# A change to a kernel

A Trainium2 kernel in Tile for eight cores. Each change is traced through the code before it is run; then its result is given, and at the end why.

## The inputs

From the reference program:

~~~python
kernel_name = 'mk_flamingo_gated_d1_seqx_r2_1efce2'
~~~

The reference program's inputs, by name, type and shape, before any split over the cores:

~~~text
x: bfloat16 [16, 100, 512]
ctx_1024: bfloat16 [16, 722, 512]
g_xattn: bfloat16 [1]
g_ffn: bfloat16 [1]
L0_xattn_w_sim: bfloat16 [1536]
L0_xattn_b_sim: bfloat16 [1]
L0_xattn_W_qv: bfloat16 [2048, 512]
L0_xattn_b_qv: bfloat16 [512]
L0_ffn_q_w: bfloat16 [512, 512]
L0_ffn_q_b: bfloat16 [512]
L0_ffn_k_w: bfloat16 [512, 256]
L0_ffn_k_b: bfloat16 [256]
L0_ffn_v_w: bfloat16 [512, 256]
L0_ffn_v_b: bfloat16 [256]
L0_ffn_o_w: bfloat16 [512, 512]
L0_ffn_o_b: bfloat16 [512]
L0_ffn_router_w: bfloat16 [512, 8]
L0_ffn_router_b: bfloat16 [8]
L0_ffn_w1: bfloat16 [8, 512, 1024]
L0_ffn_b1: bfloat16 [8, 1024]
L0_ffn_w2: bfloat16 [8, 1024, 512]
L0_ffn_b2: bfloat16 [8, 512]
~~~

## The kernel

This version passes the check below.

~~~python
import concourse.bass as bass
import concourse.tile as tile
from concourse import mybir
from concourse.kernels.custom_comms.operand import get_peer_info
from concourse.libnrt import ArmIdentity
BF = mybir.dt.bfloat16
F32 = mybir.dt.float32
AF = mybir.ActivationFunctionType
ALU = mybir.AluOpType
AX = mybir.AxisListType
ET_ = mybir.EngineType
CORES = ("core_a", "core_b", "hbm")
T = 100
L = 722
NE = 8
SOLO = 2
def input_shard_spec():
    return {"x": (CORES, None, None), "ctx_1024": (CORES, None, None)}
def kernel(tc, ins, outs):
    nc = tc.nc
    out = outs[0]
    V, S, G, P = nc.vector, nc.scalar, nc.gpsimd, nc.tensor
    D = nc.sync.dma_start
    with tc.sbuf_pool(name="sb", bufs=1) as sb, tc.psum_pool(name="ps", bufs=1) as psp:
        def t(name, shape, dt=BF):
            return sb.tile(shape, dt, name=name)
        def bank(name, shape, dt=F32):
            return psp.tile(shape, dt, name=name, tag="w", bufs=8)
        def pair(name, shape, dt=BF):
            return [t(f"{name}{b}", shape, dt) for b in range(2)]
        def row2(ap):
            return ap.rearrange("(o c) -> o c", o=1)
        ones = t("ones", [128, 512])
        V.memset(ones[:], 1.0)
        ident = t("ident", [128, 128])
        identf = t("identf", [128, 128], F32)
        mhalf = t("mhalf", [128, 1], F32)
        lastrow = t("lastrow", [T + 1, T])
        xid = t("xid", [T + 1, T])
        QBO, KBO, VBO, RBO, LW = 0, 512, 1024, 1280, 1288
        line = t("line", [128, LW])
        vaug = pair("vaug", [T, 16, 17])
        lom = t("lom", [128, 1], F32)
        pidx = t("pidx", [128, 1], mybir.dt.int32)
        E, En = pair("E", [T, L]), pair("En", [T, 768])
        x_sb = [t(f"x{b}", [T + 1, 512]) for b in range(2)]
        wline, spread = t("wline", [128, 1024]), t("spread", [128, T])
        rows = t("rows", [4, 128])
        grow = t("grow", [1, 4])
        ctx_sb = [t(f"ctx{b}", [128, 6, 512]) for b in range(2)]
        wqv = sb.tile([128, 16, 512], BF, name="wqv", tag="big")
        def load_ctx(b):
            main = ins["ctx_1024"][b, 0:640, :].rearrange("(p t) d -> p t d", t=5)
            for lo, hi in ((0, 2), (2, 4), (4, 5)):
                D(out=ctx_sb[b][:, lo:hi, :], in_=main[:, lo:hi, :])
            D(out=ctx_sb[b][0:82, 5, :], in_=ins["ctx_1024"][b, 640:722, :])
        def load_w(i):
            D(out=wqv[:, 4 * i:4 * i + 4, :], in_=ins["L0_xattn_W_qv"][512 * i:512 * i + 512, :].rearrange("(k p) n -> p k n", p=128))
        D(out=x_sb[0][0:T, :], in_=ins["x"][0])
        S.dma_start(out=wline[96:128, :], in_=row2(ins["L0_xattn_w_sim"][512:1536]).to_broadcast([32, 1024]))
        G.memset(wline[0:96, :], 0.0)
        V.memset(spread[:], 0.0)
        V.memset(spread[96:128, :], 0.03125)
        S.dma_start(out=grow[:, 0:1], in_=row2(ins["g_xattn"]))
        S.dma_start(out=grow[:, 1:2], in_=row2(ins["g_ffn"]))
        load_ctx(0)
        D(out=x_sb[1][0:T, :], in_=ins["x"][1])
        load_w(0)
        load_ctx(1)
        load_w(1)
        kwc = t("kwc", [128, 4, 256])
        D(out=kwc[:], in_=ins["L0_ffn_k_w"].rearrange("(k p) n -> p k n", p=128))
        qw = t("qw", [128, 4, 512])
        D(out=qw[:], in_=ins["L0_ffn_q_w"].rearrange("(k p) n -> p k n", p=128))
        load_w(2)
        load_w(3)
        vw = t("vw", [128, 4, 256])
        ow = t("ow", [128, 2, 512])
        rw = t("rw", [128, 4, 8])
        rows2 = t("rows2", [68, 128])
        b2_sb = t("b2_sb", [8, 512])
        def load_small():
            for u in range(2):
                D(out=line[0:1, QBO:QBO + 512].rearrange("o (h u c) -> o h u c", u=2, c=16)[:, :, u, :],
                  in_=ins["L0_ffn_q_b"].rearrange("(o h c) -> o h c", o=1, c=32)[:, :, 0:16])
                D(out=line[0:1, KBO:KBO + 512].rearrange("o (h u c) -> o h u c", u=2, c=16)[:, :, u, :],
                  in_=ins["L0_ffn_k_b"].rearrange("(o h c) -> o h c", o=1, c=16))
            D(out=vw[:], in_=ins["L0_ffn_v_w"].rearrange("(k p) n -> p k n", p=128))
            D(out=line[0:1, VBO:VBO + 256], in_=row2(ins["L0_ffn_v_b"]))
            D(out=ow[:], in_=ins["L0_ffn_o_w"][0:256, :].rearrange("(k p) n -> p k n", p=128))
            D(out=rw[:], in_=ins["L0_ffn_router_w"].rearrange("(k p) n -> p k n", p=128))
            D(out=line[0:1, RBO:RBO + 8], in_=row2(ins["L0_ffn_router_b"]))
            D(out=rows2[0:4, :], in_=ins["L0_ffn_o_b"].rearrange("(r c) -> r c", c=128))
            D(out=rows2[4:68, :], in_=ins["L0_ffn_b1"].rearrange("e (r c) -> (e r) c", c=128))
            D(out=b2_sb[:], in_=ins["L0_ffn_b2"][:, :])
        def load_expert(e, nm):
            w1 = sb.tile([128, 4, 1024], BF, name=f"w1_{nm}", tag="w1", bufs=5)
            D(out=w1[:], in_=ins["L0_ffn_w1"][e].rearrange("(k p) n -> p k n", p=128))
            w2 = sb.tile([128, 8, 512], BF, name=f"w2_{nm}", tag="w2", bufs=5)
            D(out=w2[:], in_=ins["L0_ffn_w2"][e].rearrange("(k p) n -> p k n", p=128))
            return w1, w2
        OB, B1 = 0, 4
        colsb = t("colsb", [128, 4])
        cols2 = t("cols2", [128, 68], F32)
        tg = t("tg", [128, 4], F32)
        def junk(n):
            for _ in range(n):
                pj = bank("junk", [128, 512])
                P.matmul(pj[:], lhsT=ones[:, 0:128], rhs=ones[:, 0:512], start=True, stop=True)
        def ln_stats(src, nm):
            st = t(f"st_{nm}", [T, 6], F32)
            mv = t(f"mv_{nm}", [T, 2], F32)
            V.bn_stats(out=st[:], in_=src)
            V.bn_aggr(out=mv[:], in_=st[:])
            rs = t(f"rs_{nm}", [T, 1], F32)
            V.tensor_scalar(out=rs[:], in0=mv[:, 1:2], scalar1=1e-5, scalar2=None, op0=ALU.add)
            G.tensor_tensor(out=rs[:], in0=rs[:], in1=mhalf[0:T, :], op=ALU.pow)
            return mv, rs
        encT, encST, encG, hqT, ehqT, ehcT, hsT = (pair(n, [128, 4, T]) for n in ("encT", "encST", "encG", "hqT", "ehqT", "ehcT", "hsT"))
        enc = pair("enc", [T, 512])
        encS = [sb.tile([T, 512], BF, name=f"encS{b}", tag=f"rowA{b}") for b in range(2)]
        eu = [sb.tile([T, 512], BF, name=f"eu{b}", tag=f"rowB{b}") for b in range(2)]
        ctxT = pair("ctxT", [128, 4, L])
        nm, m, rinv, r = (pair(n, [T, 1], F32) for n in ("nm", "m", "rinv", "r"))
        nmh, rsum = pair("nmh", [T, 2], F32), pair("rsum", [T, 2], F32)
        ET = pair("ET", [128, 6, T])
        sims = [[None] * 2 for _ in range(2)]
        ys, x2s, bases, hss, lnx, pw, phs, phcs, pcs = ([None] * 2 for _ in range(9))
        rb = pair("rb", [T, 128], F32)
        ecol = pair("ecol", [T, 1])
        def w_bcast():
            for i in range(2):
                pw[i] = bank(f"pw{i}", [T, 512])
                P.matmul(pw[i][:], lhsT=spread[:], rhs=wline[:, (1 - i) * 512:(2 - i) * 512], start=True, stop=True)
        def stats_x(b):
            lnx[b] = ln_stats(x_sb[b][0:T, :], f"x{b}")
        def do_eu(b):
            V.scalar_tensor_tensor(out=eu[b][:], in0=x_sb[b][0:T, :], scalar=lnx[b][0][:, 0:1], in1=pw[0][:], op0=ALU.subtract, op1=ALU.mult)
        def do_encS(b):
            V.scalar_tensor_tensor(out=encS[b][:], in0=eu[b][:], scalar=lnx[b][1][:], in1=pw[1][:], op0=ALU.mult, op1=ALU.add)
        def do_enc(b):
            mv, rs = lnx[b]
            V.tensor_scalar(out=enc[b][:], in0=x_sb[b][0:T, :], scalar1=mv[:, 0:1], scalar2=rs[:], op0=ALU.subtract, op1=ALU.mult)
        def row_tr(src, dst, nm_):
            pt = bank(nm_, [128, 4, T], BF)
            for k in range(4):
                P.transpose(pt[:, k, :], src[:, k * 128:(k + 1) * 128], ident[0:T, 0:T])
            S.copy(out=dst[:], in_=pt[:])
            return pt
        def enc_gate(b):
            V.tensor_scalar(out=encG[b][:], in0=encT[b][:], scalar1=tg[:, 0:1], scalar2=None, op0=ALU.mult)
        def ctx_tr(b, q):
            pc = bank(f"ctxp{b}_{q}", [128, 4, 256], BF)
            for tt in (2 * q, 2 * q + 1):
                n = 128 if tt < 5 else 82
                o = (tt % 2) * 128
                for k in range(4):
                    P.transpose(pc[:, k, o:o + n], ctx_sb[b][0:n, tt, k * 128:(k + 1) * 128], ident[0:n, 0:n])
            return pc
        def ctx_ev(b, q, pc, op, k0, k1):
            wdt = 256 if q < 2 else 210
            op(out=ctxT[b][:, k0:k1, q * 256:q * 256 + wdt], in_=pc[:, k0:k1, 0:wdt])
        def sim_mm(b, h):
            sims[b][h] = bank(f"sim{b}{h}", [T, 361])
            for k in range(4):
                P.matmul(sims[b][h][:], lhsT=encST[b][:, k, :], rhs=ctxT[b][:, k, h * 361:(h + 1) * 361], start=k == 0, stop=k == 3)
            V.tensor_reduce(out=nmh[b][:, h:h + 1], in_=sims[b][h][:], axis=AX.X, op=ALU.max, negate=True)
        def soft(b):
            V.tensor_tensor(out=nm[b][:], in0=nmh[b][:, 0:1], in1=nmh[b][:, 1:2], op=ALU.min)
            for u in range(2):
                S.activation(out=E[b][:, u * 361:(u + 1) * 361], in_=sims[b][u][:], func=AF.Exp, bias=nm[b][:], accum_out=rsum[b][:, u:u + 1])
        def soft2(b):
            V.tensor_tensor(out=rinv[b][:], in0=rsum[b][:, 0:1], in1=rsum[b][:, 1:2], op=ALU.add)
            V.reciprocal(out=rinv[b][:], in_=rinv[b][:])
            V.tensor_scalar(out=En[b][:, 0:L], in0=E[b][:], scalar1=rinv[b][:], scalar2=None, op0=ALU.mult)
        def et_mm(b):
            pe = bank(f"ETp{b}", [128, 6, T], BF)
            for tt in range(6):
                P.transpose(pe[:, tt, :], En[b][:, tt * 128:tt * 128 + 128], ident[0:T, 0:T])
            V.tensor_copy(out=ET[b][:, 0:3, :], in_=pe[:, 0:3, :])
            S.copy(out=ET[b][:, 3:6, :], in_=pe[:, 3:6, :])
        def hq_mm(b):
            ph = bank(f"hqp{b}", [128, 4, T])
            for k in range(4):
                for tt in range(6):
                    n = 128 if tt < 5 else 82
                    P.matmul(ph[:, k, :], lhsT=ctx_sb[b][0:n, tt, k * 128:(k + 1) * 128], rhs=ET[b][0:n, tt, :], start=tt == 0, stop=tt == 5)
            S.activation(out=hqT[b][:], in_=ph[:], func=AF.Copy, scale=tg[:, 0:1])
            V.tensor_tensor(out=ehqT[b][:], in0=ph[:], in1=encG[b][:], op=ALU.mult)
        def r_mm(b):
            pr = bank(f"rt{b}", [T, 1])
            for k in range(4):
                P.matmul(pr[:], lhsT=encT[b][:, k, :], rhs=colsb[:, k:k + 1], start=k == 0, stop=k == 3)
            V.tensor_scalar(out=m[b][:], in0=nm[b][:], scalar1=-1.0, scalar2=tg[0:T, 2:3], op0=ALU.mult, op1=ALU.add)
            V.tensor_tensor(out=r[b][:], in0=pr[:], in1=m[b][:], op=ALU.add)
            G.tensor_copy(out=rb[b][:], in_=r[b][:].to_broadcast([T, 128]))
        def prow_mm(b):
            prow = bank(f"rrow{b}", [128, T])
            P.matmul(prow[:], lhsT=rb[b][:], rhs=identf[0:T, 0:T], start=True, stop=True)
            nR = t(f"nR{b}", [128, 1], F32)
            V.tensor_reduce(out=nR[:], in_=prow[:], axis=AX.X, op=ALU.max, negate=True)
            S.activation(out=ecol[b][:], in_=r[b][:], func=AF.Exp, bias=nR[0:T, :])
        def hc_mm(b):
            phc = bank(f"hcp{b}", [128, 5])
            for k in range(4):
                P.matmul(phc[:, k:k + 1], lhsT=enc[b][:, k * 128:(k + 1) * 128], rhs=ecol[b][:], start=True, stop=True)
            P.matmul(phc[:, 4:5], lhsT=ones[0:T, 0:128], rhs=ecol[b][:], start=True, stop=True)
            rS = t(f"rS{b}", [128, 1], F32)
            V.reciprocal(out=rS[:], in_=phc[:, 4:5])
            hc = t(f"hc{b}", [128, 4], F32)
            V.tensor_scalar(out=hc[:], in0=phc[:, 0:4], scalar1=rS[:], scalar2=None, op0=ALU.mult)
            G.tensor_tensor(out=ehcT[b][:], in0=encG[b][:], in1=hc[:].unsqueeze(2).to_broadcast([128, 4, T]), op=ALU.mult)
        def y_part(b, part, kidx, stop=False, ks=range(4)):
            for k in ks:
                P.matmul(ys[b][:], lhsT=part[b][:, k, :], rhs=wqv[:, kidx + k, :], start=False, stop=stop and k == 3)
        def y_begin(b):
            ys[b] = bank(f"y{b}", [T, 512])
            P.matmul(ys[b][:], lhsT=xid[:], rhs=x_sb[b][:], start=True, stop=False)
            y_part(b, encG, 0)
        def x2_ln(b):
            mv, rs = ln_stats(ys[b][:], f"y{b}")
            hs = sb.tile([T, 512], BF, name=f"hs{b}", tag=f"rowB{b}")
            for u in range(2):
                c = slice(u * 256, u * 256 + 256)
                V.tensor_scalar(out=hs[:, c], in0=ys[b][:, c], scalar1=mv[:, 0:1], scalar2=rs[:], op0=ALU.subtract, op1=ALU.mult)
            x2s[b], hss[b] = (mv, rs), hs
        def base_coef(b):
            mv, rs = x2s[b]
            ab = t(f"ab{b}", [T, 2], F32)
            G.tensor_tensor(out=ab[:, 1:2], in0=rs[:], in1=tg[0:T, 1:2], op=ALU.mult)
            G.tensor_scalar(out=ab[:, 0:1], in0=ab[:, 1:2], scalar1=1.0, scalar2=None, op0=ALU.add)
            G.tensor_tensor(out=ab[:, 1:2], in0=ab[:, 1:2], in1=mv[:, 0:1], op=ALU.mult)
            G.tensor_scalar(out=ab[:, 1:2], in0=ab[:, 1:2], scalar1=-1.0, scalar2=None, op0=ALU.mult)
            x2s[b] = ab
        def base_op(b):
            ab = x2s[b]
            base = t(f"base{b}", [T, 512], F32)
            S.activation(out=base[:], in_=ys[b][:], func=AF.Identity, scale=ab[:, 0:1], bias=ab[:, 1:2])
            bases[b] = base
        qd = qw[:].rearrange("p k (h u c) -> p k h u c", u=2, c=16)
        kd = t("kd", [128, 4, 16, 2, 16])
        QT, KT, mT = pair("QT", [128, 4, T]), pair("KT", [128, 4, T]), t("mT", [128, 4, 2, T])
        aoT = pair("aoT", [128, 2, T])
        nm16 = pair("nm16_", [T, 4, 4])
        psts, EA, aon = ([[None] * 4 for _ in range(2)] for _ in range(3))
        def dup():
            for u in range(2):
                if u:
                    G.tensor_copy(out=qd[:, :, :, 1, :], in_=qd[:, :, :, 0, :])
                G.tensor_copy(out=kd[:, :, :, u, :], in_=kwc[:].rearrange("p k (h c) -> p k h c", c=16))
        def hs_tr(b):
            pt = bank(f"hsp{b}", [128, 4, T], BF)
            for k in range(4):
                P.transpose(pt[:, k, :], hss[b][:, k * 128:(k + 1) * 128], ident[0:T, 0:T])
            S.copy(out=hsT[b][:], in_=pt[:])
        def q_mm(b):
            pq = bank(f"pq{b}", [128, 4, T])
            for tt in range(4):
                P.matmul(pq[:, tt], lhsT=line[:, QBO + tt * 128:QBO + (tt + 1) * 128], rhs=ones[:, 0:T], start=True, stop=False)
                for k in range(4):
                    P.matmul(pq[:, tt], lhsT=qd[:, k, 4 * tt:4 * tt + 4].rearrange("p h u c -> p (h u c)"), rhs=hsT[b][:, k, :], start=False, stop=k == 3)
            qhi = t(f"qhi{b}", [128, 4, T])
            S.copy(out=qhi[:], in_=pq[:])
            V.scalar_tensor_tensor(out=QT[b][:], in0=qhi[:], scalar=lom[:], in1=pq[:], op0=ALU.mult, op1=ALU.add)
        def k_mm(b):
            pk = bank(f"pk{b}", [128, 4, T])
            for tt in range(4):
                P.matmul(pk[:, tt], lhsT=line[:, KBO + tt * 128:KBO + (tt + 1) * 128], rhs=ones[:, 0:T], start=True, stop=False)
                for k in range(4):
                    P.matmul(pk[:, tt], lhsT=kd[:, k, 4 * tt:4 * tt + 4].rearrange("p h u c -> p (h u c)"), rhs=hsT[b][:, k, :], start=False, stop=k == 3)
            S.copy(out=KT[b][:], in_=pk[:])
        def v_mm(b):
            pv = bank(f"pv{b}", [T, 256])
            P.matmul(pv[:], lhsT=ones[:, 0:T], rhs=line[:, VBO:VBO + 256], start=True, stop=False)
            for k in range(4):
                P.matmul(pv[:], lhsT=hsT[b][:, k, :], rhs=vw[:, k, :], start=False, stop=k == 3)
            S.copy(out=vaug[b][:, :, 0:16], in_=pv[:].rearrange("p (h c) -> p h c", c=16))
        def s_mm(b, a):
            psn = bank(f"S{b}{a}", [T, 4, T])
            for tt in range(4):
                P.matmul(psn[:, tt, :], lhsT=QT[b][32 * a:32 * a + 32, tt, :], rhs=KT[b][32 * a:32 * a + 32, tt, :], start=True, stop=True)
            V.tensor_reduce(out=nm16[b][:, a, :], in_=psn[:], axis=AX.X, op=ALU.max, negate=True)
        def st_mm(b, a):
            pst = bank(f"ST{b}{a}", [T, 4, T])
            psts[b][a] = pst
            for tt in range(4):
                P.matmul(pst[:, tt, :], lhsT=KT[b][32 * a:32 * a + 32, tt, :], rhs=QT[b][32 * a:32 * a + 32, tt, :], start=tt == 0, stop=False, skip_group_check=True)
        last_exp = [None]
        def mx_mm(b, a):
            pst = psts[b][a]
            for tt in range(4):
                P.matmul(pst[:, tt, :], lhsT=nm16[b][:, a, tt:tt + 1].to_broadcast([T, T]), rhs=ident[0:T, 0:T], start=False, stop=tt == 3, skip_group_check=True)
            EA[b][a] = t(f"EA{b}{a}", [T, 4, T])
            last_exp[0] = S.activation(out=EA[b][a][:], in_=pst[:], func=AF.Exp, scale=0.25)
        def av_mm(b):
            pao = bank(f"ao{b}", [T, 16, 17])
            for a in range(4):
                for tt in range(4):
                    h = 4 * tt + a
                    P.matmul(pao[:, h, :], lhsT=EA[b][a][:, tt, :], rhs=vaug[b][:, h, :], start=True, stop=True)
            rec = t(f"rec{b}", [T, 16], F32)
            V.reciprocal(out=rec[:], in_=pao[:, :, 16])
            aon[b] = t(f"aon{b}", [T, 256])
            V.tensor_tensor(out=aon[b][:].rearrange("p (h c) -> p h c", c=16), in0=pao[:, :, 0:16], in1=rec[:].unsqueeze(2).to_broadcast([T, 16, 16]), op=ALU.mult)
        def ao_tr(b):
            pa = bank(f"aoTp{b}", [128, 2, T], BF)
            for k in range(2):
                P.transpose(pa[:, k, :], aon[b][:, k * 128:(k + 1) * 128], ident[0:T, 0:T])
            V.tensor_copy(out=aoT[b][:], in_=pa[:])
        def pm_mm(b):
            for hf in range(2):
                pm = bank(f"pm{b}{hf}", [128, 2, T])
                for u in range(2):
                    tt = 2 * hf + u
                    for k in range(2):
                        P.matmul(pm[:, u], lhsT=ow[:, k, tt * 128:(tt + 1) * 128], rhs=aoT[b][:, k, :], start=k == 0, stop=k == 1)
                for u in range(2):
                    tt = 2 * hf + u
                    if hf == 0:
                        S.activation(out=mT[:, tt, b, :], in_=pm[:, u], func=AF.Identity, bias=cols2[:, OB + tt:OB + tt + 1])
                    else:
                        V.tensor_scalar(out=mT[:, tt, b, :], in0=pm[:, u], scalar1=cols2[:, OB + tt:OB + tt + 1], scalar2=None, op0=ALU.add)
        comb = pair("comb", [T, 8])
        cb = t("cb", [128, 8, 2, T])
        combT = pair("combT", [8, T])
        def router(b):
            pl = bank(f"pl{b}", [T, 8])
            P.matmul(pl[:], lhsT=ones[:, 0:T], rhs=line[:, RBO:RBO + 8], start=True, stop=False)
            for k in range(4):
                P.matmul(pl[:], lhsT=mT[:, k, b, :], rhs=rw[:, k, :], start=False, stop=k == 3)
            top, ex, msk, den = (t(f"{n}{b}", [T, 8], F32) for n in ("top", "ex", "msk", "den"))
            zs, sm, hm = (t(f"{n}{b}", [T, 1], F32) for n in ("zs", "sm", "hm"))
            V.max(out=top[:], in_=pl[:])
            V.tensor_scalar(out=hm[:], in0=top[:, 0:1], scalar1=-0.5, scalar2=None, op0=ALU.mult)
            S.activation(out=ex[:], in_=pl[:], func=AF.Tanh, scale=0.5, bias=hm[:])
            V.tensor_scalar(out=den[:], in0=ex[:], scalar1=-1.0, scalar2=1.0, op0=ALU.mult, op1=ALU.add)
            V.reciprocal(out=den[:], in_=den[:])
            V.scalar_tensor_tensor(out=ex[:], in0=ex[:], scalar=1.0, in1=den[:], op0=ALU.add, op1=ALU.mult, accum_out=zs[:])
            V.scalar_tensor_tensor(out=msk[:], in0=pl[:], scalar=top[:, 1:2], in1=ex[:], op0=ALU.is_ge, op1=ALU.mult, accum_out=sm[:])
            V.scalar_tensor_tensor(out=sm[:], in0=zs[:], scalar=1e-8, in1=sm[:], op0=ALU.mult, op1=ALU.add)
            V.reciprocal(out=sm[:], in_=sm[:])
            V.tensor_scalar(out=comb[b][:], in0=msk[:], scalar1=sm[:], scalar2=None, op0=ALU.mult)
        def cb_mm(b, e0):
            pcb = bank(f"pcb{b}{e0}", [128, 4, T])
            for u in range(4):
                P.matmul(pcb[:, u, :], lhsT=comb[b][:, e0 + u:e0 + u + 1].to_broadcast([T, 128]), rhs=ident[0:T, 0:T], start=True, stop=True)
            V.tensor_copy(out=cb[:, e0:e0 + 4, b, :], in_=pcb[:])
        def combt_mm(b):
            pct = bank(f"pct{b}", [8, T], BF)
            P.transpose(pct[:], comb[b][:], ident[0:T, 0:T])
            V.tensor_copy(out=combT[b][:], in_=pct[:])
        accs = {}
        begun = [False, False]
        def acc_mm(b, dt_, lhsT, rhs, stop):
            P.matmul(accs[b][:, dt_ * T:(dt_ + 1) * T], lhsT=lhsT, rhs=rhs, start=not begun[b], stop=stop, skip_group_check=True)
            begun[b] = True
        def b2_mm(b):
            for dt_ in range(4):
                acc_mm(b, dt_, b2_sb[:, dt_ * 128:(dt_ + 1) * 128], combT[b][:], False)
        pend = []
        def drain_one(last=()):
            w2, f, hw, bs = pend.pop(0)
            for b in bs:
                for dt_ in range(4):
                    acc_mm(b, dt_, w2[:, f, dt_ * 128:(dt_ + 1) * 128], hw[:, b - bs[0], :], b in last)
        def h1_mm(nm_, w1, e, f, bs):
            nb = len(bs)
            p1 = bank(f"h{nm_}_{f}", [128, nb, T])
            for k in range(4):
                P.matmul(p1[:], lhsT=w1[:, k, f * 128:(f + 1) * 128], rhs=mT[:, k, bs[0]:bs[0] + nb, :], start=k == 0, stop=k == 3)
            g1 = sb.tile([128, 2, T], BF, name=f"g{nm_}_{f}", tag="g1", bufs=12)
            if True:
                S.activation(out=g1[:, 0:nb, :], in_=p1[:], func=AF.Gelu, bias=cols2[:, B1 + e * 8 + f:B1 + e * 8 + f + 1])
            return g1
        def hw_op(nm_, w2, e, f, bs, g1):
            nb = len(bs)
            hw = sb.tile([128, 2, T], BF, name=f"hw{nm_}_{f}", tag="hw", bufs=12)
            V.tensor_tensor(out=hw[:, 0:nb, :], in0=g1[:, 0:nb, :], in1=cb[:, e, bs[0]:bs[0] + nb, :], op=ALU.mult)
            pend.append((w2, f, hw, bs))
        mine = [None] * 2
        def finish(b):
            moA, moB = t(f"moA{b}", [128, 2, T]), t(f"moB{b}", [128, 2, T])
            V.tensor_copy(out=moA[:].rearrange("p a t -> p (a t)"), in_=accs[b][:, 0:200])
            S.copy(out=moB[:].rearrange("p a t -> p (a t)"), in_=accs[b][:, 200:400])
            po = bank(f"po{b}", [T, 512], BF)
            mine[b] = sb.tile([T, 512], BF, name=f"mine{b}", tag=f"rowA{b}")
            for k in range(4):
                P.transpose(po[:, k * 128:(k + 1) * 128], (moA, moB)[k // 2][:, k % 2, :], ident[:])
            V.scalar_tensor_tensor(out=mine[b][:], in0=po[:], scalar=tg[0:T, 3:4], in1=bases[b][:], op0=ALU.mult, op1=ALU.add)
        with tc.manual_schedule(engines={ET_.PE, ET_.Pool, ET_.DVE, ET_.Activation}):
            V.memset(ident[:], 0.0)
            V.memset(identf[:], 0.0)
            V.memset(mhalf[:], -0.5)
            for idt in (ident, identf):
                G.affine_select(out=idt[:], in_=idt[:], compare_op=ALU.not_equal, fill=1.0, base=0,
                                pattern=[[-1, 128]], channel_multiplier=1)
            G.dma_start(out=grow[:, 2:3], in_=row2(ins["L0_xattn_b_sim"]))
            for b in range(2):
                G.dma_start(out=x_sb[b][T:T + 1, :], in_=row2(ins["L0_xattn_b_qv"]))
            junk(4)
            w_bcast()
            stats_x(0)
            do_eu(0)
            do_encS(0)
            c0 = ctx_tr(0, 0)
            ctx_ev(0, 0, c0, S.copy, 0, 4)
            c1 = ctx_tr(0, 1)
            do_enc(0)
            pg = bank("gp", [128, 3])
            P.matmul(pg[:], lhsT=ones[0:1, 0:128], rhs=grow[:, 0:3], start=True, stop=True)
            S.activation(out=tg[:, 0:2], in_=pg[:, 0:2], func=AF.Tanh)
            S.copy(out=tg[:, 2:3], in_=pg[:, 2:3])
            row_tr(encS[0], encST[0], "encSp0")
            ctx_ev(0, 1, c1, V.tensor_copy, 0, 4)
            c2 = ctx_tr(0, 2)
            ctx_ev(0, 2, c2, V.tensor_copy, 0, 2)
            ctx_ev(0, 2, c2, S.copy, 2, 4)
            pe0 = row_tr(enc[0], encT[0], "encp0")
            S.activation(out=encG[0][:], in_=pe0[:], func=AF.Copy, scale=tg[:, 0:1])
            G.dma_start(out=rows[:], in_=ins["L0_xattn_w_sim"][0:512].rearrange("(r c) -> r c", c=128))
            G.memset(lastrow[:], 0.0)
            G.affine_select(out=lastrow[:], in_=lastrow[:], compare_op=ALU.is_gt, fill=1.0, base=T, pattern=[[0, T]], channel_multiplier=-1)
            G.tensor_scalar(out=lastrow[:], in0=lastrow[:], scalar1=tg[0:T + 1, 0:1], scalar2=None, op0=ALU.mult)
            G.tensor_tensor(out=xid[:], in0=lastrow[:], in1=ident[0:T + 1, 0:T], op=ALU.add)
            sim_mm(0, 0)
            stats_x(1)
            sim_mm(0, 1)
            c0 = ctx_tr(1, 0)
            ctx_ev(1, 0, c0, S.copy, 2, 4)
            soft(0)
            ctx_ev(1, 0, c0, V.tensor_copy, 0, 2)
            do_eu(1)
            do_encS(1)
            for b in range(2):
                G.memset(En[b][:, L:768], 0.0)
            G.memset(line[:], 0.0)
            load_small()
            ws = {e: load_expert(e, e) for e in range(NE)}
            G.iota(pidx[:], pattern=[[0, 1]], base=0, channel_multiplier=1)
            for b in range(2):
                G.memset(vaug[b][:], 1.0)
            G.tensor_scalar(out=tg[:, 3:4], in0=tg[:, 1:2], scalar1=0.3, scalar2=None, op0=ALU.mult)
            y_begin(0)
            c1 = ctx_tr(1, 1)
            ctx_ev(1, 1, c1, S.copy, 0, 4)
            c2 = ctx_tr(1, 2)
            row_tr(encS[1], encST[1], "encSp1")
            soft2(0)
            ctx_ev(1, 2, c2, V.tensor_copy, 0, 2)
            ctx_ev(1, 2, c2, S.copy, 2, 4)
            do_enc(1)
            et_mm(0)
            colp = bank("colp", [128, 4], BF)
            P.transpose(colp[:], rows[:], ident[0:4, 0:4])
            V.tensor_copy(out=colsb[:], in_=colp[:])
            r_mm(0)
            pe1 = row_tr(enc[1], encT[1], "encp1")
            enc_gate(1)
            sim_mm(1, 0)
            sim_mm(1, 1)
            prow_mm(0)
            hq_mm(0)
            soft(1)
            hc_mm(0)
            V.tensor_scalar(out=pidx[:], in0=pidx[:], scalar1=4, scalar2=1, op0=ALU.logical_shift_right, op1=ALU.bitwise_and)
            V.tensor_copy(out=lom[:], in_=pidx[:])
            V.tensor_scalar(out=lom[:], in0=lom[:], scalar1=-1.0, scalar2=None, op0=ALU.mult)
            y_begin(1)
            r_mm(1)
            soft2(1)
            dup()
            y_part(0, hqT, 4)
            et_mm(1)
            prow_mm(1)
            y_part(0, ehqT, 8)
            hq_mm(1)
            y_part(0, ehcT, 12, True)
            hc_mm(1)
            x2_ln(0)
            y_part(1, hqT, 4)
            y_part(1, ehqT, 8)
            y_part(1, ehcT, 12, True, range(2))
            hs_tr(0)
            y_part(1, ehcT, 12, True, range(2, 4))
            base_coef(0)
            x2_ln(1)
            q_mm(0)
            k_mm(0)
            base_coef(1)
            v_mm(0)
            hs_tr(1)
            base_op(0)
            for a in range(4):
                s_mm(0, a)
            q_mm(1)
            base_op(1)
            colp2 = bank("colp2", [128, 68], BF)
            P.transpose(colp2[:], rows2[:], ident[0:68, 0:68])
            V.tensor_copy(out=cols2[:], in_=colp2[:])
            st_mm(0, 0)
            st_mm(0, 1)
            k_mm(1)
            mx_mm(0, 0)
            mx_mm(0, 1)
            st_mm(0, 2)
            st_mm(0, 3)
            mx_mm(0, 2)
            mx_mm(0, 3)
            v_mm(1)
            s_mm(1, 0)
            s_mm(1, 1)
            av_mm(0)
            s_mm(1, 2)
            s_mm(1, 3)
            st_mm(1, 0)
            st_mm(1, 1)
            mx_mm(1, 0)
            mx_mm(1, 1)
            st_mm(1, 2)
            st_mm(1, 3)
            mx_mm(1, 2)
            mx_mm(1, 3)
            ao_tr(0)
            pm_mm(0)
            av_mm(1)
            router(0)
            for b in range(2):
                accs[b] = bank(f"acc{b}", [128, 4 * T])
            side = [lambda: None, lambda: ao_tr(1), lambda: None, lambda: pm_mm(1), lambda: None, lambda: router(1), lambda: (cb_mm(0, 0), cb_mm(0, 4)),  lambda: None, lambda: None, lambda: None,
                    lambda: combt_mm(0), lambda: None, lambda: None, lambda: (cb_mm(1, 0), cb_mm(1, 4), combt_mm(1)), lambda: b2_mm(0), lambda: b2_mm(1)]
            LAG = 9
            todo = [(e, f, (b,)) for b in range(2) for e in range(SOLO) for f in range(8)]
            todo += [(e, f, (0, 1)) for e in range(SOLO, NE - 1) for f in range(8)]
            todo += [(NE - 1, f, (b,)) for b in range(2) for f in range(8)]
            wait = []
            last = {0: len(todo) - 9, 1: len(todo) - 1}
            done = 0
            for i in range(len(todo) + LAG):
                if i < len(todo):
                    e, f, bs = todo[i]
                    wait.append((f"{e}b{bs[0]}", ws[e][1], e, f, bs, h1_mm(f"{e}b{bs[0]}", ws[e][0], e, f, bs)))
                if side:
                    side.pop(0)()
                if i >= 8:
                    while wait:
                        hw_op(*wait.pop(0))
                if i >= LAG:
                    drain_one(tuple(b for b in range(2) if last[b] == done))
                    if done == last[0]:
                        finish(0)
                    done += 1
            finish(1)
        every = sb.tile([T, 2, 8, 512], BF, name="every", tag="big")
        place = {a.logical: a.pa for a in (ArmIdentity(k, n=128) for k in range(128))}
        rows_out = out.rearrange("(r b) t d -> t b r d", r=8)
        with tc.collective(replica_groups=[list(range(8))], shared_outs=[every[:]], sems=2) as cc:
            cc.wait_entry_barrier(synchronizes=[every[:]])
            for arm in tc.SwitchCoreId([ET_.Pool, ET_.SP], n=128):
                rk = arm.logical % 8
                dst = place[arm.logical - rk]
                if rk:
                    peer = get_peer_info(arm.pa, dst)
                    for b in range(2):
                        cc.remote_dma(every[:, b, rk, :], mine[b][:], remote_sem=cc.sems[b], pid=peer.peer_pid,
                                      routing_id=peer.peer_routing_id, dma_engine_mask=peer.peer_dma_mask)
                else:
                    n = sum(bin(get_peer_info(place[arm.logical + q], dst).peer_dma_mask).count("1") for q in range(1, 8))
                    for b in range(2):
                        D(out=rows_out[:, b, 0:1], in_=mine[b][:].unsqueeze(1))
                        cc.wait_inc(cc.sems[b], n, acquire=[every[:, b]], block_collective=True)
                        D(out=rows_out[:, b, 1:8], in_=every[:, b, 1:8, :])
~~~

## The check

Each version is built for the chip and then run in the instruction-level simulator with its race detector on. The run must end, and the outputs must be finite and agree with the reference within bounds. A version can fail by a data race, a semaphore race, a deadlock, NaN or inf, wrong values, a read of memory that it has not written, or a refusal by the build. The simulator fills memory that was never written with NaN and refuses most reads of bytes that still belong to an earlier tile. Tile gives a tile its slot at its first write; tiles of one tag take their slots in the order in which the code first writes them, while other ready work may be reordered; a deadlock over slots is found when the kernel is built. The race detector takes semaphore waits and drains, with what follows from them, as order. Queue order serves between TensorE's matmuls and transposes, except in the row-tile case below; on another engine it does not order a compute instruction's write after an earlier compute instruction's read, whatever the distance. It also counts as data races, when nothing orders them, two engines on one PSUM bank and 32-partition quadrant, reads included; two matmuls from different row tiles of one tiling mode into one bank and quadrant; and two Pool instructions in which different Q7 cores both read or both write the same 16 partitions, the cores being counted from each operand's start partition. A wait on an engine's compute instruction covers its earlier compute instructions. Most reads of SBUF or PSUM bytes last written under another tensor's name are refused, padding included.

## Change 1, to the kernel above

~~~diff
--- before.py
+++ after.py
@@ -120,7 +120,7 @@
         enc = pair("enc", [T, 512])
         encS = [sb.tile([T, 512], BF, name=f"encS{b}", tag=f"rowA{b}") for b in range(2)]
         eu = [sb.tile([T, 512], BF, name=f"eu{b}", tag=f"rowB{b}") for b in range(2)]
-        ctxT = pair("ctxT", [128, 4, L])
+        ctxT = [sb.tile([128, 4, L], BF, name=f"ctxT{b}", tag=f"ctxT{b}") for b in range(2)]
         nm, m, rinv, r = (pair(n, [T, 1], F32) for n in ("nm", "m", "rinv", "r"))
         nmh, rsum = pair("nmh", [T, 2], F32), pair("rsum", [T, 2], F32)
         ET = pair("ET", [128, 6, T])
@@ -240,6 +240,10 @@
         qd = qw[:].rearrange("p k (h u c) -> p k h u c", u=2, c=16)
         kd = t("kd", [128, 4, 16, 2, 16])
         QT, KT, mT = pair("QT", [128, 4, T]), pair("KT", [128, 4, T]), t("mT", [128, 4, 2, T])
+        QM = [None] * 2
+        def qm_zero(b):
+            QM[b] = sb.tile([128, 4, 4, T], BF, name=f"QM{b}", tag=f"ctxT{b}")
+            G.memset(QM[b][:], 0.0)
         aoT = pair("aoT", [128, 2, T])
         nm16 = pair("nm16_", [T, 4, 4])
         psts, EA, aon = ([[None] * 4 for _ in range(2)] for _ in range(3))
@@ -262,6 +266,8 @@
             qhi = t(f"qhi{b}", [128, 4, T])
             S.copy(out=qhi[:], in_=pq[:])
             V.scalar_tensor_tensor(out=QT[b][:], in0=qhi[:], scalar=lom[:], in1=pq[:], op0=ALU.mult, op1=ALU.add)
+            for a in range(4):
+                (V.tensor_copy if a < 3 else G.tensor_copy)(out=QM[b][32 * a:32 * a + 32, :, a, :], in_=QT[b][32 * a:32 * a + 32, :, :])
         def k_mm(b):
             pk = bank(f"pk{b}", [128, 4, T])
             for tt in range(4):
@@ -275,29 +281,27 @@
             for k in range(4):
                 P.matmul(pv[:], lhsT=hsT[b][:, k, :], rhs=vw[:, k, :], start=False, stop=k == 3)
             S.copy(out=vaug[b][:, :, 0:16], in_=pv[:].rearrange("p (h c) -> p h c", c=16))
-        def s_mm(b, a):
-            psn = bank(f"S{b}{a}", [T, 4, T])
-            for tt in range(4):
-                P.matmul(psn[:, tt, :], lhsT=QT[b][32 * a:32 * a + 32, tt, :], rhs=KT[b][32 * a:32 * a + 32, tt, :], start=True, stop=True)
-            V.tensor_reduce(out=nm16[b][:, a, :], in_=psn[:], axis=AX.X, op=ALU.max, negate=True)
-        def st_mm(b, a):
-            pst = bank(f"ST{b}{a}", [T, 4, T])
-            psts[b][a] = pst
-            for tt in range(4):
-                P.matmul(pst[:, tt, :], lhsT=KT[b][32 * a:32 * a + 32, tt, :], rhs=QT[b][32 * a:32 * a + 32, tt, :], start=tt == 0, stop=False, skip_group_check=True)
-        last_exp = [None]
-        def mx_mm(b, a):
-            pst = psts[b][a]
-            for tt in range(4):
-                P.matmul(pst[:, tt, :], lhsT=nm16[b][:, a, tt:tt + 1].to_broadcast([T, T]), rhs=ident[0:T, 0:T], start=False, stop=tt == 3, skip_group_check=True)
-            EA[b][a] = t(f"EA{b}{a}", [T, 4, T])
-            last_exp[0] = S.activation(out=EA[b][a][:], in_=pst[:], func=AF.Exp, scale=0.25)
+        def s_mm(b, tt):
+            psn = bank(f"S{b}{tt}", [T, 4, T])
+            for a in range(4):
+                P.matmul(psn[:, a, :], lhsT=QM[b][:, tt, a, :], rhs=KT[b][:, tt, :], start=True, stop=True)
+            V.tensor_reduce(out=nm16[b][:, tt, :], in_=psn[:], axis=AX.X, op=ALU.max, negate=True)
+        def st_mm(b, tt):
+            pst = bank(f"ST{b}{tt}", [T, 4, T])
+            psts[b][tt] = pst
+            P.matmul(pst[:], lhsT=KT[b][:, tt, :], rhs=QM[b][:, tt], start=True, stop=False, skip_group_check=True)
+        def mx_mm(b, tt):
+            pst = psts[b][tt]
+            for a in range(4):
+                P.matmul(pst[:, a, :], lhsT=nm16[b][:, tt, a:a + 1].to_broadcast([T, T]), rhs=ident[0:T, 0:T], start=False, stop=a == 3, skip_group_check=True)
+            EA[b][tt] = t(f"EA{b}{tt}", [T, 4, T])
+            S.activation(out=EA[b][tt][:], in_=pst[:], func=AF.Exp, scale=0.25)
         def av_mm(b):
             pao = bank(f"ao{b}", [T, 16, 17])
-            for a in range(4):
-                for tt in range(4):
+            for tt in range(4):
+                for a in range(4):
                     h = 4 * tt + a
-                    P.matmul(pao[:, h, :], lhsT=EA[b][a][:, tt, :], rhs=vaug[b][:, h, :], start=True, stop=True)
+                    P.matmul(pao[:, h, :], lhsT=EA[b][tt][:, a, :], rhs=vaug[b][:, h, :], start=True, stop=True)
             rec = t(f"rec{b}", [T, 16], F32)
             V.reciprocal(out=rec[:], in_=pao[:, :, 16])
             aon[b] = t(f"aon{b}", [T, 256])
@@ -316,14 +320,14 @@
                         P.matmul(pm[:, u], lhsT=ow[:, k, tt * 128:(tt + 1) * 128], rhs=aoT[b][:, k, :], start=k == 0, stop=k == 1)
                 for u in range(2):
                     tt = 2 * hf + u
-                    if hf == 0:
+                    if hf == 1 and b == 0:
                         S.activation(out=mT[:, tt, b, :], in_=pm[:, u], func=AF.Identity, bias=cols2[:, OB + tt:OB + tt + 1])
                     else:
                         V.tensor_scalar(out=mT[:, tt, b, :], in0=pm[:, u], scalar1=cols2[:, OB + tt:OB + tt + 1], scalar2=None, op0=ALU.add)
         comb = pair("comb", [T, 8])
         cb = t("cb", [128, 8, 2, T])
         combT = pair("combT", [8, T])
-        def router(b):
+        def router(b, aside=None):
             pl = bank(f"pl{b}", [T, 8])
             P.matmul(pl[:], lhsT=ones[:, 0:T], rhs=line[:, RBO:RBO + 8], start=True, stop=False)
             for k in range(4):
@@ -333,6 +337,8 @@
             V.max(out=top[:], in_=pl[:])
             V.tensor_scalar(out=hm[:], in0=top[:, 0:1], scalar1=-0.5, scalar2=None, op0=ALU.mult)
             S.activation(out=ex[:], in_=pl[:], func=AF.Tanh, scale=0.5, bias=hm[:])
+            if aside:
+                aside()
             V.tensor_scalar(out=den[:], in0=ex[:], scalar1=-1.0, scalar2=1.0, op0=ALU.mult, op1=ALU.add)
             V.reciprocal(out=den[:], in_=den[:])
             V.scalar_tensor_tensor(out=ex[:], in0=ex[:], scalar=1.0, in1=den[:], op0=ALU.add, op1=ALU.mult, accum_out=zs[:])
@@ -344,7 +350,7 @@
             pcb = bank(f"pcb{b}{e0}", [128, 4, T])
             for u in range(4):
                 P.matmul(pcb[:, u, :], lhsT=comb[b][:, e0 + u:e0 + u + 1].to_broadcast([T, 128]), rhs=ident[0:T, 0:T], start=True, stop=True)
-            V.tensor_copy(out=cb[:, e0:e0 + 4, b, :], in_=pcb[:])
+            (S.copy if e0 else V.tensor_copy)(out=cb[:, e0:e0 + 4, b, :], in_=pcb[:])
         def combt_mm(b):
             pct = bank(f"pct{b}", [8, T], BF)
             P.transpose(pct[:], comb[b][:], ident[0:T, 0:T])
@@ -368,13 +374,13 @@
             p1 = bank(f"h{nm_}_{f}", [128, nb, T])
             for k in range(4):
                 P.matmul(p1[:], lhsT=w1[:, k, f * 128:(f + 1) * 128], rhs=mT[:, k, bs[0]:bs[0] + nb, :], start=k == 0, stop=k == 3)
-            g1 = sb.tile([128, 2, T], BF, name=f"g{nm_}_{f}", tag="g1", bufs=12)
+            g1 = sb.tile([128, 2, T], BF, name=f"g{nm_}_{f}", tag="g1", bufs=13)
             if True:
                 S.activation(out=g1[:, 0:nb, :], in_=p1[:], func=AF.Gelu, bias=cols2[:, B1 + e * 8 + f:B1 + e * 8 + f + 1])
             return g1
         def hw_op(nm_, w2, e, f, bs, g1):
             nb = len(bs)
-            hw = sb.tile([128, 2, T], BF, name=f"hw{nm_}_{f}", tag="hw", bufs=12)
+            hw = sb.tile([128, 2, T], BF, name=f"hw{nm_}_{f}", tag="hw", bufs=13)
             V.tensor_tensor(out=hw[:, 0:nb, :], in0=g1[:, 0:nb, :], in1=cb[:, e, bs[0]:bs[0] + nb, :], op=ALU.mult)
             pend.append((w2, f, hw, bs))
         mine = [None] * 2
@@ -387,6 +393,7 @@
             for k in range(4):
                 P.transpose(po[:, k * 128:(k + 1) * 128], (moA, moB)[k // 2][:, k % 2, :], ident[:])
             V.scalar_tensor_tensor(out=mine[b][:], in0=po[:], scalar=tg[0:T, 3:4], in1=bases[b][:], op0=ALU.mult, op1=ALU.add)
+        dmy = t("dmy", [1, 1])
         with tc.manual_schedule(engines={ET_.PE, ET_.Pool, ET_.DVE, ET_.Activation}):
             V.memset(ident[:], 0.0)
             V.memset(identf[:], 0.0)
@@ -468,7 +475,9 @@
             y_begin(1)
             r_mm(1)
             soft2(1)
+            qm_zero(0)
             dup()
+            qm_zero(1)
             y_part(0, hqT, 4)
             et_mm(1)
             prow_mm(1)
@@ -520,15 +529,16 @@
             st_mm(1, 3)
             mx_mm(1, 2)
             mx_mm(1, 3)
+            S.activation(out=dmy[:], in_=EA[1][3][0:1, 0, 0:1], func=AF.Gelu)
             ao_tr(0)
             pm_mm(0)
             av_mm(1)
-            router(0)
+            router(0, lambda: ao_tr(1))
             for b in range(2):
                 accs[b] = bank(f"acc{b}", [128, 4 * T])
-            side = [lambda: None, lambda: ao_tr(1), lambda: None, lambda: pm_mm(1), lambda: None, lambda: router(1), lambda: (cb_mm(0, 0), cb_mm(0, 4)),  lambda: None, lambda: None, lambda: None,
-                    lambda: combt_mm(0), lambda: None, lambda: None, lambda: (cb_mm(1, 0), cb_mm(1, 4), combt_mm(1)), lambda: b2_mm(0), lambda: b2_mm(1)]
-            LAG = 9
+            side = {2: lambda: pm_mm(1), 7: lambda: cb_mm(0, 0), 8: lambda: router(1), 13: lambda: (cb_mm(0, 4), combt_mm(0)),
+                    18: lambda: cb_mm(1, 0), 22: lambda: cb_mm(1, 4), 24: lambda: combt_mm(1), 27: lambda: b2_mm(0), 28: lambda: b2_mm(1)}
+            LAG = 10
             todo = [(e, f, (b,)) for b in range(2) for e in range(SOLO) for f in range(8)]
             todo += [(e, f, (0, 1)) for e in range(SOLO, NE - 1) for f in range(8)]
             todo += [(NE - 1, f, (b,)) for b in range(2) for f in range(8)]
@@ -539,9 +549,9 @@
                 if i < len(todo):
                     e, f, bs = todo[i]
                     wait.append((f"{e}b{bs[0]}", ws[e][1], e, f, bs, h1_mm(f"{e}b{bs[0]}", ws[e][0], e, f, bs)))
-                if side:
-                    side.pop(0)()
-                if i >= 8:
+                if i in side:
+                    side[i]()
+                if i >= 9:
                     while wait:
                         hw_op(*wait.pop(0))
                 if i >= LAG:
~~~

### Trace

1. The hunks, in order.
- `ctxT` moves from a pair with its own names to tags `ctxT0` and `ctxT1`, [128,4,722] BF.
- New `QM[b]` is [128,4,4,100] BF on the same tag `ctxT{b}`, zeroed on Pool by `qm_zero`.
- `q_mm` gains four copies QT to QM, three on DVE and one on Pool.
- `s_mm`, `st_mm`, `mx_mm` and `av_mm` are indexed by tt instead of a, contracting over 128 rows. This touches the banks `S*` and `ST*`, plus `nm16` and `EA`. `last_exp` goes.
- `pm_mm` picks another engine for the `mT` writes. `router` takes `aside`. `cb_mm` with e0=4 uses ACT.
- Tags `g1` and `hw` go from 12 to 13 bufs. New `dmy` is [1,1].
- `qm_zero(0)` and `qm_zero(1)` stand around `dup()`. A Gelu into `dmy` follows `mx_mm(1, 3)`.
- `side` becomes a dict with other trip numbers, `LAG` goes from 9 to 10, and the `hw_op` gate goes from 8 to 9.

2. Slot sharing. ctxT takes 4·722·2 = 5776 bytes per partition and QM takes 4·4·100·2 = 3200, so QM fits in the slot. The last reads of ctxT[b] are the `sim_mm(b, 1)` matmuls. `sim_mm(1, 1)` stands before `y_begin(1)`, and both `qm_zero` calls stand after it. The Pool memset waits for PE work that does not need QM, so no cycle arises. `G.memset(QM[b][:], 0.0)` covers all 3200 bytes on 128 partitions under QM's name, so no later QM read meets ctxT bytes.

3. Pool against Pool on QM. The memset starts at partition 0, so core 6 writes 96–111 and core 7 writes 112–127. The a=3 copy starts at partition 96, so counted from its operand start, cores 0 and 1 write those partitions. The Trainium skill's GPSIMD page says that consecutive Pool instructions are no barrier between cores. Is there a semaphore chain?
- For b=0, `dup()` writes `qd[:, :, :, 1, :]` on Pool after memset QM0. PE's `q_mm(0)` waits for it, which covers the memset. DVE's QT write waits for PE, and the Pool copy reads QT and so waits for DVE.
- For b=1, `hc_mm(1)` issues the Pool write of `ehcT[1]` after `qm_zero(1)`. PE reads it in `y_part(1, ehcT, 12, ...)`, before `q_mm(1)`. DVE and then the Pool copy follow.
Both chains close the suspicion.

4. Mathematics of the masked QM. Block tt of QT holds head 4tt+a on partitions 32a to 32a+31. QM[:, tt, a, :] keeps those rows and zeros the rest. KT[:, tt, :] is written on all 128 partitions. So `psn[:, a, :]` is that head's [query, key] score, and `nm16[:, tt, a]` is its negated maximum. `st_mm` streams [128,4,100] = 400 columns into 1600 bytes, within one 2048-byte bank. Its `start=True` sets the bits of all 400 columns, and the four `mx_mm` matmuls with start=False then add, adding nm16[q] to column (a,q). `av_mm` takes `EA[b][tt][:, a, :]` for h=4tt+a. Indices agree throughout, and full-row matmuls bring no second row tile into a bank.

5. Smaller edits.
- `mT`: hf and b still cover tt=0..3 for each b.
- `ao_tr(1)` inside `router(0)` reads `aon[1]`, written by `av_mm(1)` just before.
- The Gelu into `dmy` reads `EA[1][3]`, written by the preceding Exp. `dmy` has no reader.
- `last_exp` has no other use.
- ACT may read PSUM for `S.copy` in `cb_mm`.
- Space grows by 2·416 bytes plus `dmy`, which is small.

6. Buffer counts in the expert loop. Up to i=9, `wait` holds items 0..9, hence 10 g1 tiles, within 13. At i=9 ten hw tiles are made. At i=10 an eleventh comes before the first `drain_one`, so 11 are pending, within 13. Afterwards one goes in and one comes out. No slot deadlock.

7. The accumulators. `drain_one` starts at i=10 with item 0, b=0, and sets `begun[0]`. Item 16 is the first for b=1 and drains at i=26, so accs[1] is begun by a w2 matmul, and `b2_mm(1)` at i=28 adds with start=False. `combT[0]` comes at i=13 and is read at 27. `combT[1]` comes at 24 and is read at 28. That order holds.

8. Is `cb` written before each `hw_op` reads it? The list `todo` begins `for b in range(2) for e in range(SOLO) for f in range(8)`, with SOLO=2:
- items 0–7: e=0, b=0
- items 8–15: e=1, b=0
- items 16–23: e=0, b=1
- items 24–31: e=1, b=1
From i=9 on, `while wait: hw_op(*wait.pop(0))` empties `wait` each trip, so item i is multiplied in trip i.
First trips: at i=9, items 0..9 read `cb[:, 0..1, 0:1, :]`. `cb_mm(0, 0)` ran at i=7 and wrote e 0..3 for b=0. Good.
Middle trip i=16: `h1_mm` takes item 16 with bs=(1,), and 16 is not in `side`. Then `hw_op` reads `cb[:, e, bs[0]:bs[0] + nb, :]` = `cb[:, 0, 1:2, :]`. The writer for b=1, e 0..3 is `cb_mm(1, 0)`, placed at `18: lambda: cb_mm(1, 0)`.

9. Could anything else have written those bytes by then? `cb = t("cb", [128, 8, 2, T])` has its own tag, with no memset. The only writes are in `cb_mm`, to `cb[:, e0:e0 + 4, b, :]`. Before trip 16, `cb_mm(0, 0)` and `cb_mm(0, 4)` have been issued, both for b=0. Could DVE run the multiplication later? DVE is in `manual_schedule`, and dependencies follow traced order: the later `cb_mm(1, 0)` write becomes a write after that read and waits for it. So items 16 and 17 read 100 never-written elements on every partition, on every schedule. The old list had `cb_mm(1, 0)` at trip 13, before 16, so the reordering opened this gap.

10. Later reads of `cb`. Item 18 reads after `cb_mm(1, 0)`, since `side` runs before `hw_op` in a trip. Joint items start at i=32 with e=2, and e 4..7 of b=1 came at 22. So exactly items 16 and 17 are affected.

11. Consequence. The bytes hold the NaN fill, so hw would be NaN, and the drain at i=26 would carry it into accs[1] and `mine[1]`. The access that breaks first is the read itself, on DVE at trip 16, before any output. A NaN report is the other face of the same fault. No race goes with it, because Tile orders the read against the later write.

12. Weighing. QM slot reuse, the Pool core pairing, the head indexing and the slot counts all close. The certain fault is `hw_op` for items 16 and 17 reading `cb[:, 0, 1, :]` before its only writer. The forecast is failure by a read of never-written memory, with NaN as the less likely label.

Verdict before the run: it reads memory that it has not written, or goes out of bounds (chance of passing: 3 in 100).

### Result

The version read memory that it had not written, or went out of bounds.

~~~text
concourse.bass_interp.WorkerFailure: Worker process crashed during simulation: 3 (exit code 1), 4 (exit code 1), 5 (exit code 1), 6 (exit code 1), 7 (exit code 1), 8 (exit code 1)
Worker 3 raised RuntimeError: Attempt to read data for sbuf tensor cb_209 (id: 92) accessed memory that's uninitialized
(The other workers' errors are in this exception's `raised`, and on stderr.)
~~~

## Trying a fix

Steps 8 and 9 of the trace found this fault: the uninitialized tensor `cb_209` in worker 3's message is `cb`, whose b=1 entries for experts 0 to 3 come only from `18: lambda: cb_mm(1, 0)`, after items 16 and 17 read them. Key 16 suffices, since `side` runs before `hw_op`.

~~~diff
--- before.py
+++ after.py
@@ -538,5 +538,5 @@
                 accs[b] = bank(f"acc{b}", [128, 4 * T])
             side = {2: lambda: pm_mm(1), 7: lambda: cb_mm(0, 0), 8: lambda: router(1), 13: lambda: (cb_mm(0, 4), combt_mm(0)),
-                    18: lambda: cb_mm(1, 0), 22: lambda: cb_mm(1, 4), 24: lambda: combt_mm(1), 27: lambda: b2_mm(0), 28: lambda: b2_mm(1)}
+                    16: lambda: cb_mm(1, 0), 22: lambda: cb_mm(1, 4), 24: lambda: combt_mm(1), 27: lambda: b2_mm(0), 28: lambda: b2_mm(1)}
             LAG = 10
             todo = [(e, f, (b,)) for b in range(2) for e in range(SOLO) for f in range(8)]
~~~

Trip 16 now writes `cb` for b=1 before its multiplication, and `comb[1]` exists since trip 8. The half written at trip 22 is first read by expert 4, after trip 32. No tile is added, and the transient `pcb10` bank is freed by its DVE copy before the accumulator of b=1 starts at trip 26. The remaining risk is a second fault behind the first, in the masked QM path or the bank order; both trace cleanly. Chance of passing: 91 in 100.

The patched version passed the check.

The run confirms that `16: lambda: cb_mm(1, 0)` ends the read of unwritten `cb` bytes, and no further fault showed in the check; the patched version was not run on a chip. The patch cures the fault in the program itself and keeps the rest of the change. The change had moved `cb_mm(1, 0)` five trips later, from 13 to 18; the patch gives up two of those five. The printed list shows no other `cb` write placed after its first reader.

## Why change 1 failed

The rule comes from the check: a DVE read of memory not yet written is refused. Tile orders accesses as they are traced, so a write traced after a read cannot supply it. In the passing kernel the same reads were safe because its `cb_mm(1, 0)` stood at trip 13.

A chip would be harmed as well (not run): by the code, the factors for two f blocks of expert 0 for b=1 would be whatever SBUF held, and would go into `accs[1]`.

The trace in hindsight. Step 8 decided it, by running trips 9 and 16 with item numbers, and step 9 closed it by showing that `cb` has no other writer. Step 1 says too much where it has all four functions contract over 128 rows: only `s_mm` and `st_mm` do, while `mx_mm` and `av_mm` contract over T=100. Step 11 put the read before any NaN in an output, and the message bears that out. The patched version leaves the QM slot sharing, the Pool core pairing and the head indexing of steps 2 to 4 unaltered, so the check passes them together; no second fault was named.

To carry over. When a change moves side work to other trips of a software-pipelined loop, list for each tile the trip of its writer and the trip of its first reader, following the queue that delays the reader rather than the place where the item is appended.
